# Reordering of the two shared MISC PSUM banks between the output projection, the y transposes and the query/key products, with matching slot moves on TensorE, ScalarE and VectorE

A Trainium2 kernel in raw Bass, reviewed for correctness before it was run.

## The reference

~~~python
import numpy as np
import jax
import jax.numpy as jnp
def _softmax(x, axis=-1):
    return jax.nn.softmax(x, axis=axis)
def _gelu(x):
    return jax.nn.gelu(x, approximate=True)
def _silu(x):
    return jax.nn.silu(x)
def _sigmoid(x):
    return jax.nn.sigmoid(x)
def _layernorm(x, axis=-1, eps=1e-05):
    m = jnp.mean(x, axis=axis, keepdims=True)
    v = jnp.var(x, axis=axis, keepdims=True)
    return (x - m) / jnp.sqrt(v + eps)
def _scatter_add(tgt, idx, src, axis=0):
    return tgt.at[idx].add(src)
def _segment_sum(src, seg, n):
    return jax.ops.segment_sum(src, seg, n)
kernel_name = 'mk_adj_resnorm_d2_adj_r2_705a81'
def setup_inputs(seed: int=0):
    np.random.seed(seed)
    _w = jnp.asarray
    def _rec_inputs():
        import jax
        import jax.numpy as jnp
        _gk = jax.random.key(seed)
        x = -0.0003929 + 0.9999 * jax.random.normal(jax.random.fold_in(_gk, 1), (16, 512, 256), jnp.float32)
        _a = jax.random.bernoulli(jax.random.fold_in(_gk, 2), 0.0078125, (512, 512))
        _a = jnp.logical_or(_a, jnp.swapaxes(_a, -1, -2))
        _a = jnp.logical_or(_a, jnp.eye(512, dtype=bool))
        _af = _a.astype(jnp.float32)
        _af = _af * jax.random.uniform(jax.random.fold_in(_gk, 3), (512, 512), jnp.float32, 0.05, 1)
        adj = _af
        return (x, adj)
    x, adj = _rec_inputs()
    def _L0_gnn_setup():
        import jax, jax.numpy as jnp
        import numpy as np
        B, N, F_IN, F_OUT = (16, 1024, 256, 256)
        key = jax.random.key(seed)
        k1, k2, k3 = jax.random.split(key, 3)
        x = jax.random.normal(k1, (B, N, F_IN), dtype=jnp.float32)
        adj = jax.random.uniform(k2, (N, N), dtype=jnp.float32)
        bound = np.sqrt(6.0 / F_OUT)
        weight = jax.random.uniform(k3, (F_IN, F_OUT), dtype=jnp.float32, minval=-bound, maxval=bound)
        bias = jnp.zeros((F_OUT,), dtype=jnp.float32)
        return {'x': x, 'adj': adj, 'weight': weight, 'bias': bias}
    _L0_gnn_all = _L0_gnn_setup()
    _L0_gnn_in = {k: v for k, v in _L0_gnn_all.items() if k in ('weight', 'bias')}
    del _L0_gnn_all
    def _L1_gnn_setup():
        import jax, jax.numpy as jnp
        import numpy as np
        B, N, D, H = (16, 1025, 256, 8)
        LN_EPS = 1e-05
        def _make_mask(key, n):
            n_proto = n - 1
            adj = jax.random.bernoulli(key, 0.03, (n_proto, n_proto)).astype(jnp.float32)
            adj = jnp.clip(adj + adj.T + jnp.eye(n_proto, dtype=jnp.float32), 0.0, 1.0)
            mask = jnp.zeros((n, n), dtype=jnp.float32)
            mask = mask.at[0, :].set(1.0).at[:, 0].set(1.0)
            mask = mask.at[1:, 1:].set(adj)
            return mask
        key = jax.random.key(seed)
        ks = jax.random.split(key, 7)
        s = 1.0 / np.sqrt(D)
        return {'x': jax.random.normal(ks[0], (B, N, D), dtype=jnp.float32), 'w_qkv': jax.random.uniform(ks[1], (D, 3 * D), dtype=jnp.float32, minval=-s, maxval=s), 'w_proj': jax.random.uniform(ks[2], (D, D), dtype=jnp.float32, minval=-s, maxval=s), 'b_proj': jnp.zeros((D,), dtype=jnp.float32), 'ln_gamma': jnp.ones((D,), dtype=jnp.float32), 'ln_beta': jnp.zeros((D,), dtype=jnp.float32), 'attn_mask': _make_mask(ks[3], N)}
    _L1_gnn_all = _L1_gnn_setup()
    _L1_gnn_in = {k: v for k, v in _L1_gnn_all.items() if k in ('w_qkv', 'w_proj', 'b_proj', 'ln_gamma', 'ln_beta')}
    del _L1_gnn_all
    return {'x': x, 'adj': adj, 'L0_gnn_weight': _L0_gnn_in['weight'], 'L0_gnn_bias': _L0_gnn_in['bias'], 'L1_gnn_w_qkv': _L1_gnn_in['w_qkv'], 'L1_gnn_w_proj': _L1_gnn_in['w_proj'], 'L1_gnn_b_proj': _L1_gnn_in['b_proj'], 'L1_gnn_ln_gamma': _L1_gnn_in['ln_gamma'], 'L1_gnn_ln_beta': _L1_gnn_in['ln_beta']}
def reference(x, adj, L0_gnn_weight, L0_gnn_bias, L1_gnn_w_qkv, L1_gnn_w_proj, L1_gnn_b_proj, L1_gnn_ln_gamma, L1_gnn_ln_beta):
    import jax
    import jax.numpy as jnp
    def _L0_gnn_ref(x, adj, weight, bias):
        import jax, jax.numpy as jnp
        import numpy as np
        B, N, F_IN, F_OUT = (16, 1024, 256, 256)
        deg = adj.sum(axis=1)
        deg_inv_sqrt = jnp.where(deg > 0, jax.lax.rsqrt(deg), 0.0)
        norm_adj = adj * deg_inv_sqrt[:, None] * deg_inv_sqrt[None, :]
        support = jnp.einsum('bni,io->bno', x, weight)
        output = jnp.einsum('nm,bmo->bno', norm_adj, support)
        return output + bias
    def _L1_gnn_ref(x, w_qkv, w_proj, b_proj, ln_gamma, ln_beta, attn_mask):
        import jax, jax.numpy as jnp
        import numpy as np
        B, N, D, H = (16, 1025, 256, 8)
        LN_EPS = 1e-05
        def _make_mask(key, n):
            n_proto = n - 1
            adj = jax.random.bernoulli(key, 0.03, (n_proto, n_proto)).astype(jnp.float32)
            adj = jnp.clip(adj + adj.T + jnp.eye(n_proto, dtype=jnp.float32), 0.0, 1.0)
            mask = jnp.zeros((n, n), dtype=jnp.float32)
            mask = mask.at[0, :].set(1.0).at[:, 0].set(1.0)
            mask = mask.at[1:, 1:].set(adj)
            return mask
        b, n, d = x.shape
        hd = d // H
        scale = hd ** (-0.5)
        qkv = (x @ w_qkv).reshape(b, n, 3, H, hd).transpose(2, 0, 3, 1, 4)
        q, k, v = (qkv[0], qkv[1], qkv[2])
        attn = jnp.einsum('bhnd,bhmd->bhnm', q, k) * scale
        attn = jnp.where(attn_mask[None, None] == 0, -jnp.inf, attn)
        attn = jax.nn.softmax(attn, axis=-1)
        o = jnp.einsum('bhnm,bhmd->bhnd', attn, v).transpose(0, 2, 1, 3).reshape(b, n, d)
        o = o @ w_proj + b_proj
        mu = jnp.mean(o, axis=-1, keepdims=True)
        var = jnp.mean(jnp.square(o - mu), axis=-1, keepdims=True)
        ln = (o - mu) * jax.lax.rsqrt(var + LN_EPS) * ln_gamma + ln_beta
        return o + ln
    x = _layernorm(x + _L0_gnn_ref(x, adj, L0_gnn_weight, L0_gnn_bias), axis=-1)
    x = _layernorm(x + _L1_gnn_ref(x, L1_gnn_w_qkv, L1_gnn_w_proj, L1_gnn_b_proj, L1_gnn_ln_gamma, L1_gnn_ln_beta, adj), axis=-1)
    return x
_drawn_inputs = setup_inputs
def setup_inputs(seed=0):
    import zlib
    import numpy as np
    out = dict(_drawn_inputs(seed))
    spreads = {'L0_gnn_bias': (0.0, 0.1),
     'L1_gnn_b_proj': (0.0, 0.1),
     'L1_gnn_ln_gamma': (1.0, 0.2),
     'L1_gnn_ln_beta': (0.0, 0.1)}
    factors = {}
    for name, (base, spread) in spreads.items():
        noise = np.random.default_rng([zlib.crc32(name.encode()), seed]).standard_normal(out[name].shape)
        drawn = base * np.exp(spread * noise) if base else spread * noise
        out[name] = jnp.asarray(drawn.astype(out[name].dtype))
    for name, factor in factors.items():
        out[name] = (out[name] * factor).astype(out[name].dtype)
    return out
~~~

## The kernel before

This version passed the check below.

Parts that the change does not touch are left out, as marked.

~~~python
import concourse.bass as bass
from concourse import mybir
from contextlib import ExitStack
def gcn_attention_resnorm_kernel(nc: bass.Bass, x, adj, w_gcn, b_gcn, w_qkv, w_proj, b_proj, ln_gamma, ln_beta, out):
    f32, f32r, bf16, i32 = mybir.dt.float32, mybir.dt.float32r, mybir.dt.bfloat16, mybir.dt.int32
    ALU, ACT, AX = mybir.AluOpType, mybir.ActivationFunctionType, mybir.AxisListType
    B, N, D = x.shape
    P = 128
    T = N // P
    C = D // P
    HD = 32
    G = C
    J = P // HD
    H = G * J
    SCALE = float(HD) ** -0.5
    EPS = 1e-5
    NEG = -1e30
    KS = 3 * HD
    KC = KS + 2
    SLOTS = 16
    QUAD = J * T
    TILES = G * QUAD
    UNITS = TILES // 2
    ST_BANKS = 3
    MS_RING, PT_RING = 4, 4
    LN1_STEPS, LN2_STEPS = 12, 34
    LOADS = 3 * 16
    x_v = x.rearrange("b (t p) i -> b p t i", p=P)
    out_v = out.rearrange("b (t p) i -> b p t i", p=P)
    def minus(b, k):
        return b - k if isinstance(b, int) else (b[0], b[1] - k)
    def live(b):
        return not isinstance(b, int) or 0 <= b < B
    def parity(b):
        return (b if isinstance(b, int) else b[1]) % 2
    def index(b):
        return b if isinstance(b, int) else b[0] * 2 + b[1]
    def upto(per, b, k):
        return per * b + k if isinstance(b, int) else b[0] * (2 * per) + (per * b[1] + k)
    def clipped(per, b, k):
        return min(upto(per, b, k), per * B) if isinstance(b, int) else upto(per, b, k)
    def upto_parity(per, b, k):
        return per * (b // 2) + k if isinstance(b, int) else b[0] * per + (per * (b[1] // 2) + k)
    def wait(eng, sem, value):
        if not isinstance(value, int) or value > 0:
            eng.wait_ge(sem, value)
    with ExitStack() as ctx:
        def sb(name, shape, dt=f32):
            return ctx.enter_context(nc.sbuf_tensor(name, shape, dt))
        def sem(name):
            return ctx.enter_context(nc.semaphore(name))
# ... lines 52 to 89 left out
        ps = ctx.enter_context(nc.psum_tensor("ps", [P, 8, N], f32))
        ST, SA, AV, MISC = 0, 3, 5, 6
# ... lines 92 to 95 left out
        adj_t_made, row_t_made, const_step, consts_made = (
            sem(n) for n in ("adj_t_made", "row_t_made", "const_step", "consts_made"))
        z_sum, gcn_sum, yt_made, qk_sum, v_sum, proj_sum = (
            sem(n) for n in ("z_sum", "gcn_sum", "yt_made", "qk_sum", "v_sum", "proj_sum"))
        sa_made, ct_made, st_made, av_made = (sem(n) for n in ("sa_made", "ct_made", "st_made", "av_made"))
        z_hi_set, r_set, yt_hi_set, qk_hi_set, v_set, o_set = (
            sem(n) for n in ("z_hi_set", "r_set", "yt_hi_set", "qk_hi_set", "v_set", "o_set"))
        row_exp, ln_sum_set, p_exp, ot_hi_set = (
            sem(n) for n in ("row_exp", "ln_sum_set", "p_exp", "ot_hi_set"))
        ln1_root, ln2_root = sem("ln1_root"), sem("ln2_root")
        x_hi_set, x_split, z_lo_set, yt_lo_set, qk_lo_set, ot_lo_set = (
            sem(n) for n in ("x_hi_set", "x_split", "z_lo_set", "yt_lo_set", "qk_lo_set", "ot_lo_set"))
        row_max, c_step, c_rows_set, ln1_step, y_set, ln2_step, res_set = (
            sem(n) for n in ("row_max", "c_step", "c_rows_set", "ln1_step", "y_set", "ln2_step", "res_set"))
# ... lines 110 to 119 left out
        def ahead(eng, value):
            return value if isinstance(value, int) else eng.to_reg(value)
        def score_tile(k):
            return k // QUAD, k % QUAD // J, k % J
# ... lines 124 to 132 left out
        def unit_of_slot(i, s):
            return (i, s - 12) if s >= 12 else (minus(i, 1), s + 4)
        @block.sync
        def _(sp):
# ... lines 137 to 144 left out
            def load_x(b, h):
                if live(b):
                    free = ahead(sp, upto(T, b, 2 * h))
                    sp.wait_ge(adj_loaded, 16)
                    wait(sp, x_split, free)
                    sp.dma_start(x_raw[:, :, :], x_v[index(b)][:, 2 * h:2 * h + 2, :]).then_inc(x_loaded, 16)
            def load_c(b, g):
                if live(b):
                    sp.wait_ge(c_rows_set, upto(G, b, g + 1))
                    for n in range(2):
                        row = q_stack[parity(b)][KS + n:KS + n + 1, g * J:(g + 1) * J, :]
                        sp.dma_start(row.rearrange("o j (t p) -> o (j t) p", p=P).bitcast(f32),
                                     c_rows[n * QUAD:(n + 1) * QUAD, :].bitcast(f32)).then_inc(c_loaded[g], 16)
            def load_stack(b, g, which):
                if live(b):
                    split = ahead(sp, upto(2 * G, b, 2 * g + which + 1))
                    free = ahead(sp, upto(2 * UNITS, minus(b, 2), (g + 1) * 2 * UNITS // G))
                    sp.wait_ge(qk_lo_set, split)
                    wait(sp, st_made, free)
                    stack = (q_stack, k_stack)[which][parity(b)]
                    done = (q_loaded, k_loaded)[which][parity(b)][g]
                    parts = ((stage_hi, stage_lo, stage_hi), (stage_hi, stage_hi, stage_lo))[which]
                    for n, part in enumerate(parts):
                        sp.dma_start(stack[n * HD:(n + 1) * HD, g * J:(g + 1) * J, :].bitcast(f32),
                                     part[:, which, :].bitcast(f32)).then_inc(done, 16)
            def store(b):
                if live(b):
# ... lines 172 to 175 left out
            def step(i):
                load_x(minus(i, -2), 0)
                load_c(minus(i, 1), 1)
                load_x(minus(i, -2), 1)
                load_stack(minus(i, -1), 0, 0)
                load_stack(minus(i, -1), 0, 1)
                load_c(i, 0)
                load_stack(minus(i, -1), 1, 0)
                load_stack(minus(i, -1), 1, 1)
                store(minus(i, 2))
            run(sp, step)
            sp.wait_ge(stored, 16 * B)
        @block.tensor
        def _(pe):
# ... lines 190 to 206 left out
            pe.wait_ge(ones_made, 5)
            def aggregate(b, c, half):
                if live(b):
                    if half == 0:
                        wait(pe, qk_lo_set, upto(2 * G, minus(b, 1), c + 3))
                    if c == 0:
                        pe.wait_ge(x_split, upto(T, b, 2 * half + 2))
                    cols = slice(c * P, (c + 1) * P)
                    terms = [(p, q) for t in (2 * half, 2 * half + 1)
                             for p, q in ((x_hi[:, t, cols], at_hi[:, t, :]), (x_lo[:, t, cols], at_hi[:, t, :]),
                                          (x_hi[:, t, cols], at_lo[:, t, :]))]
                    for n, (p, q) in enumerate(terms):
                        last = nc.tensor.matmul(ps[:, misc_bank(c), :], p, q, start=half == 0 and n == 0,
                                                stop=half == 1 and n == len(terms) - 1)
                    if half == 1:
                        last.then_inc(z_sum, 1)
            def gcn(b, t):
                if live(b):
                    h, n = t // 2, t % 2
                    if n == 0:
                        pe.wait_ge(z_lo_set, upto(C, b, C))
                    rows, dst = slice(t * P, (t + 1) * P), ps[:, misc_bank(h), n * D:(n + 1) * D]
                    nc.tensor.matmul(dst, bias_sel[:, :], bias_rows[:, 0, :], start=True, stop=False)
                    nc.tensor.matmul(dst, ident_r[:, :], x_hi[:, t, :], start=False, stop=False)
                    nc.tensor.matmul(dst, ident_r[:, :], x_lo[:, t, :], start=False, stop=False)
                    last = split_sum(dst, [((z_hi[:, c, rows], z_lo[:, c, rows]), (wg_hi[:, c, :], wg_lo[:, c, :]))
                                           for c in range(C)], first=False)
                    if n == 1:
                        last.then_inc(gcn_sum, 1)
            def transpose_y(b, c):
                if live(b):
                    wait(pe, v_set, upto(2, minus(b, 1), c + 1))
                    wait(pe, o_set, upto(2, minus(b, 3), c + 1))
                    if c == 0:
                        pe.wait_ge(y_set, upto(T, b, T))
                    for t in range(T):
                        last = nc.tensor.transpose(ps[:, misc_bank(c), t * P:(t + 1) * P],
                                                   y[:, parity(b), t, c * P:(c + 1) * P], ident[:, :])
                    last.then_inc(yt_made, 1)
            def queries_keys(b, g, which):
                if live(b):
                    if g == 0 and which == 0:
                        pe.wait_ge(yt_lo_set, upto(C, b, C))
                    if g:
                        pe.wait_ge(qk_lo_set, upto(2 * G, b, which + 1))
                    cols = slice(which * D + g * P, which * D + (g + 1) * P)
                    split_sum(ps[:, misc_bank(2 * g + which), :],
                              [((wq_hi[:, c, cols], wq_lo[:, c, cols]), (yt_hi[:, c, :], yt_lo[:, c, :]))
                               for c in range(C)]).then_inc(qk_sum, 1)
            def values(b, h):
                if live(b):
                    pe.wait_ge(qk_lo_set, upto(2 * G, b, h + 3))
                    pe.wait_ge(r_set, clipped(2, minus(b, -1), h + 1))
                    for n in range(2):
                        rows = slice((2 * h + n) * P, (2 * h + n + 1) * P)
                        last = split_sum(ps[:, misc_bank(h), n * D:(n + 1) * D],
                                         [((yt_hi[:, c, rows], yt_lo[:, c, rows]),
                                           (wq_hi[:, c, 2 * D:3 * D], wq_lo[:, c, 2 * D:3 * D])) for c in range(C)])
                    last.then_inc(v_sum, 1)
            def project(b, h):
                if live(b):
                    wait(pe, o_set, upto(2, minus(b, 1), h + 1))
                    pe.wait_ge(v_set, clipped(2, minus(b, -2), h + 1))
                    if h == 0:
                        pe.wait_ge(ot_lo_set, upto(G, b, G))
                    for n in range(2):
                        rows, dst = slice((2 * h + n) * P, (2 * h + n + 1) * P), ps[:, misc_bank(h), n * D:(n + 1) * D]
                        nc.tensor.matmul(dst, bias_sel[:, :], bias_rows[:, 1, :], start=True, stop=False)
                        last = split_sum(dst, [((ot_hi[:, c, rows], ot_lo[:, c, rows]), (wp_hi[:, c, :], wp_lo[:, c, :]))
                                               for c in range(C)], first=False)
                    last.then_inc(proj_sum, 1)
            def wait_turn(b, turn):
                before = turn - 2
                if before == 4:
                    wait(pe, c_rows_set, upto(G, minus(b, 1), 2))
                elif before == 21:
                    wait(pe, c_rows_set, upto(G, b, 1))
                else:
                    tile = before if before < 4 else before - 1 if before < 21 else before - 2
                    value = upto(TILES, b, tile + 1)
                    wait(pe, row_max, min(value, TILES * B) if isinstance(value, int) else value)
            def score(b, k):
                if live(b):
                    g, t, j = score_tile(k)
                    if k % QUAD == 0:
                        pe.wait_ge(q_loaded[parity(b)][g], upto_parity(LOADS, b, LOADS))
                        pe.wait_ge(k_loaded[parity(b)][g], upto_parity(LOADS, b, LOADS))
                    turn = k if k < 4 else k + 1 if k < 20 else k + 2
                    wait_turn(b, turn)
                    nc.tensor.matmul(ps[:, SA + turn % 2, :], q_stack[parity(b)][0:KS, g * J + j, t * P:(t + 1) * P],
                                     k_stack[parity(b)][0:KS, g * J + j, :], start=True, stop=True).then_inc(sa_made, 1)
            def transpose_c(b, g):
                if live(b):
                    turn = (21, 4)[g]
                    pe.wait_ge(c_step, upto(3 * G, b, 3 * g + 3))
                    wait_turn(minus(b, -g), turn)
                    nc.tensor.transpose(ps[0:2 * QUAD, SA + turn % 2, 0:P],
                                        c_parts[:, g, :, :].rearrange("p h c -> p (h c)").bitcast(f32),
                                        ident[:, :]).then_inc(ct_made, 1)
            def score_t(b, u):
                if live(b):
                    g, m, p = u // (2 * T), u // 2 % T, u % 2
                    if u % (2 * T) == 0:
                        pe.wait_ge(c_loaded[g], upto(32, b, 32))
                    for n in range(2):
                        h = g * J + 2 * p + n
                        bank, before = st_bank(u, n)
                        wait(pe, p_exp, upto(2 * UNITS, b, before + 1))
                        nc.tensor.matmul(ps[:, bank, :], k_stack[parity(b)][0:KC, h, m * P:(m + 1) * P],
                                         q_stack[parity(b)][0:KC, h, :], start=True, stop=True).then_inc(st_made, 1)
            def weigh(b, g, m):
                if live(b):
                    if m == 0:
                        wait(pe, ot_lo_set, upto(G, b, g))
                        pe.wait_ge(v_set, upto(2, b, 2))
                    pe.wait_ge(p_masked, upto(UNITS, b, g * 2 * T + 2 * m + 2))
                    for j in range(J):
                        u = 2 * m + j // 2
                        h = g * J + j
                        last = nc.tensor.matmul(ps[j * HD:(j + 1) * HD, AV, :], v[:, parity(b), m, h * HD:(h + 1) * HD],
                                                pt[:, u % PT_RING, j % 2, :], start=m == 0, stop=m == T - 1)
                    last.then_inc(av_made, 1)
            def step(i):
                first, front, back = minus(i, -2), minus(i, -1), minus(i, 2)
                for s in range(SLOTS):
                    score_t(*unit_of_slot(i, s))
                    score(i, 2 * s)
                    score(i, 2 * s + 1)
                    if s % 2 == 1:
                        n = (s - 15) % 16 // 2
                        weigh(i if s == 15 else minus(i, 1), n // T, n % T)
                    if s == 0:
                        values(i, 1)
                    if s in (1, 2):
                        project(back, s - 1)
                    if s == 3:
                        transpose_y(front, 0)
                        transpose_y(front, 1)
                    if 4 <= s < 8:
                        queries_keys(front, (s - 4) // 2, s % 2)
                    if 8 <= s < 12:
                        aggregate(first, (s - 8) // 2, s % 2)
                    if s in (13, 14):
                        gcn(first, 2 * s - 26)
                        gcn(first, 2 * s - 25)
                    if s == 15:
                        values(front, 0)
                    if s == 1:
                        transpose_c(minus(i, 1), 1)
                    if s == 9:
                        transpose_c(i, 0)
            run(pe, step)
        @block.scalar
        def _(act):
            act.wait_ge(deg_step, 3)
            nc.scalar.activation(deg_root[:, :], deg[:, :], ACT.Sqrt).then_inc(root_made, 1)
            nc.scalar.preload_act_table_set("natural_log_exp_and_others")
            def z_hi_part(b, c):
                if live(b):
                    act.wait_ge(z_sum, upto(C, b, c + 1))
                    nc.scalar.activation(z_hi[:, c, :], ps[:, misc_bank(c), :], ACT.Copy).then_inc(z_hi_set, 1)
            def yt_hi_part(b, c):
                if live(b):
                    act.wait_ge(yt_made, upto(C, b, c + 1))
                    nc.scalar.activation(yt_hi[:, c, :], ps[:, misc_bank(c), :], ACT.Copy).then_inc(yt_hi_set, 1)
            def qk_hi(b, g, which):
                if live(b):
                    act.wait_ge(qk_sum, upto(2 * G, b, 2 * g + which + 1))
                    loaded = (q_loaded, k_loaded)[which]
                    if g:
                        act.wait_ge(loaded[parity(b)][0], upto_parity(LOADS, b, LOADS))
                    else:
                        wait(act, loaded[1 - parity(b)][G - 1], upto_parity(LOADS, minus(b, 1), LOADS))
                    nc.scalar.activation(stage_hi[:, which, :], ps[:, misc_bank(2 * g + which), :], ACT.Copy,
                                         scale=(SCALE, 1.0)[which]).then_inc(qk_hi_set, 1)
            def v_copy(b, h):
                if live(b):
                    act.wait_ge(v_sum, upto(2, b, h + 1))
                    nc.scalar.activation(v[:, parity(b), 2 * h:2 * h + 2, :], ps[:, misc_bank(h), :], ACT.Copy).then_inc(v_set, 1)
            def o_copy(b, h):
                if live(b):
                    act.wait_ge(proj_sum, upto(2, b, h + 1))
                    wait(act, ln2_step, upto(LN2_STEPS, minus(b, 1), 21))
                    nc.scalar.activation(o[:, 2 * h:2 * h + 2, :], ps[:, misc_bank(h), :], ACT.Copy).then_inc(o_set, 1)
            def r_copy(b, h):
                if live(b):
                    act.wait_ge(gcn_sum, upto(2, b, h + 1))
                    wait(act, yb_set, upto(2, minus(b, 2), h + 1))
                    nc.scalar.activation(y[:, parity(b), 2 * h:2 * h + 2, :], ps[:, misc_bank(h), :],
                                         ACT.Copy).then_inc(r_set, 1)
            def ot_round(b, g):
                if live(b):
                    act.wait_ge(av_made, upto(G * T, b, (g + 1) * T))
                    wait(act, proj_sum, upto(2, b, 0))
                    nc.scalar.activation(ot_hi[:, g, :], ps[:, AV, :], ACT.Copy).then_inc(ot_hi_set, 1)
            def exp_t(b, u):
                if live(b):
                    for n in range(2):
                        act.wait_ge(st_made, upto(2 * UNITS, b, 2 * u + n + 1))
                        if n == 0:
                            wait(act, av_made, upto(G * T, b, (u - PT_RING) // 2 + 1))
                        nc.scalar.activation(pt[:, u % PT_RING, n, :], ps[:, st_bank(u, n)[0], :],
                                             ACT.Exp).then_inc(p_exp, 1)
            def exp_row(b, k):
                if live(b):
                    act.wait_ge(row_max, upto(TILES, b, k + 1))
                    col = slice(column(k), column(k) + 1)
                    nc.scalar.activation(neg_s[:, k % MS_RING, :], neg_s[:, k % MS_RING, :], ACT.Exp, bias=neg_max[:, parity(b), col],
                                         scale=-1.0, accum_out=sums[:, col]).then_inc(row_exp, 1)
            def ln_sum(b, g):
                if live(b):
                    act.wait_ge(row_exp, upto(TILES, b, (g + 1) * QUAD))
                    cols = slice(g * QUAD, (g + 1) * QUAD)
                    nc.scalar.activation(ln_sums[:, cols], sums[:, cols], ACT.Ln).then_inc(ln_sum_set, 1)
            def inverse_root(b, n):
                if live(b):
                    step_sem, root_sem, steps, k, per, at = (
                        (ln1_step, ln1_root, LN1_STEPS, 9, 2, 0), (ln2_step, ln2_root, LN2_STEPS, 9, 4, 0),
                        (ln2_step, ln2_root, LN2_STEPS, 31, 4, 2))[n]
                    act.wait_ge(step_sem, upto(steps, b, k))
                    nc.scalar.activation(root[n][:, :], var_eps[n][:, :], ACT.Ln).then_inc(root_sem, 1)
                    act.wait_ge(root_sem, upto(per, b, at + 1))
                    nc.scalar.activation(root[n][:, :], root[n][:, :], ACT.Exp, scale=-0.5).then_inc(root_sem, 1)
            def step(i):
                first, front, last, back = minus(i, -2), minus(i, -1), minus(i, 1), minus(i, 2)
                for s in range(SLOTS):
                    exp_row(i if s else last, (2 * s - 2) % TILES)
                    if s in (0, 1):
                        v_copy(i, s)
                    if s in (2, 3):
                        o_copy(back, s - 2)
                    if s == 4:
                        yt_hi_part(front, 0)
                        yt_hi_part(front, 1)
                    if 5 <= s < 9:
                        qk_hi(front, (s - 5) // 2, (s - 5) % 2)
                    if s in (14, 15):
                        r_copy(first, s - 14)
                    if s in (6, 14):
                        ot_round(last, (s - 6) // 8)
                    exp_row(i if s else last, (2 * s - 1) % TILES)
                    if s in (10, 12):
                        z_hi_part(first, (s - 10) // 2)
                    if s == 1:
                        inverse_root(front, 0)
                    if s == 6:
                        inverse_root(back, 1)
                    if s == 14:
                        inverse_root(back, 2)
                    exp_t(*unit_of_slot(i, s))
                    if s == 0:
                        ln_sum(last, 1)
                    if s == 8:
                        ln_sum(i, 0)
            run(act, step)
        @block.vector
        def _(dve):
            deg_n, const_n = [0], [0]
            def deg_link(ins):
                deg_n[0] += 1
                ins.then_inc(deg_step, 1)
                dve.wait_ge(deg_step, deg_n[0])
            dve.wait_ge(adj_loaded, 16)
            deg_link(nc.vector.reduce_sum(d_inv[:, :], adj_raw, axis=AX.X))
            deg_link(nc.vector.tensor_scalar(deg_pos[:, :], d_inv[:, :], 0.0, None, ALU.is_gt))
            deg_link(nc.vector.tensor_scalar_max(deg[:, :], d_inv[:, :], 1e-30))
            nc.vector.tensor_scalar(negmask[:, :, :], adj_raw, 0.0, NEG, ALU.is_equal, ALU.mult)
# ... lines 474 to 502 left out
            nc.vector.tensor_copy(ident_r[:, :], ident[:, :])
            dve.wait_ge(adj_t_made, 1)
            nc.vector.tensor_scalar(keep_t[:, :, :], ps[:, 0:4, :], 0.0, None, ALU.not_equal)
            dve.wait_ge(row_t_made, 1)
            for m in range(T):
                nc.vector.tensor_scalar(at_hi[:, m, :], ps[:, 4 + m, :], d_inv[:, m:m + 1], None,
                                        ALU.mult).then_inc(const_step, 1)
                const_n[0] += 1
                dve.wait_ge(const_step, const_n[0])
                made = nc.vector.scalar_tensor_tensor(at_lo[:, m, :], ps[:, 4 + m, :], d_inv[:, m:m + 1],
                                                      at_hi[:, m, :].bitcast(f32), ALU.mult, ALU.subtract)
            made.then_inc(consts_made, 1)
            def split_x(b, t):
                if live(b):
                    if t == 0:
                        wait(dve, gcn_sum, upto(2, b, 0))
                    if t % 2 == 0:
                        dve.wait_ge(x_loaded, upto(32, b, 8 * t + 16))
                    raw = x_raw[:, t % 2, :]
                    nc.vector.tensor_copy(x_hi[:, t, :], raw).then_inc(x_hi_set, 1)
                    dve.wait_ge(x_hi_set, upto(T, b, t + 1))
                    nc.vector.tensor_tensor(x_lo[:, t, :], raw, x_hi[:, t, :].bitcast(f32),
                                            ALU.subtract).then_inc(x_split, 1)
            def remainder(lo, hi, bank):
                return nc.vector.tensor_tensor(lo, ps[:, bank, :], hi.bitcast(f32), ALU.subtract)
            def z_lo_part(b, c):
                if live(b):
                    dve.wait_ge(z_hi_set, upto(C, b, c + 1))
                    remainder(z_lo[:, c, :], z_hi[:, c, :], misc_bank(c)).then_inc(z_lo_set, 1)
            def yt_lo_part(b, c):
                if live(b):
                    dve.wait_ge(yt_hi_set, upto(C, b, c + 1))
                    remainder(yt_lo[:, c, :], yt_hi[:, c, :], misc_bank(c)).then_inc(yt_lo_set, 1)
            def qk_lo(b, g, which):
                if live(b):
                    dve.wait_ge(qk_hi_set, upto(2 * G, b, 2 * g + which + 1))
                    nc.vector.scalar_tensor_tensor(stage_lo[:, which, :], ps[:, misc_bank(2 * g + which), :], (SCALE, 1.0)[which],
                                                   stage_hi[:, which, :].bitcast(f32), ALU.mult,
                                                   ALU.subtract).then_inc(qk_lo_set, 1)
            def ot_lo_part(b, g):
                if live(b):
                    dve.wait_ge(ot_hi_set, upto(G, b, g + 1))
                    remainder(ot_lo[:, g, :], ot_hi[:, g, :], AV).then_inc(ot_lo_set, 1)
            def c_column(b, g):
                if live(b):
                    dve.wait_ge(ln_sum_set, upto(G, b, g + 1))
                    cols = slice(g * QUAD, (g + 1) * QUAD)
                    nc.vector.tensor_tensor(c_col[:, :], neg_max[:, parity(b), cols], ln_sums[:, cols],
                                            ALU.subtract).then_inc(c_step, 1)
                    dve.wait_ge(c_step, upto(3 * G, b, 3 * g + 1))
                    nc.vector.tensor_copy(c_parts[:, g, 0, :], c_col[:, :]).then_inc(c_step, 1)
                    dve.wait_ge(c_step, upto(3 * G, b, 3 * g + 2))
                    nc.vector.tensor_tensor(c_parts[:, g, 1, :], c_col[:, :], c_parts[:, g, 0, :].bitcast(f32),
                                            ALU.subtract).then_inc(c_step, 1)
            def c_row_copy(b, g):
                if live(b):
                    dve.wait_ge(ct_made, upto(G, b, g + 1))
                    wait(dve, c_loaded[1 - g], upto(32, b, 32 * g))
                    turn = (21, 4)[g]
                    nc.vector.tensor_copy(c_rows[:, :], ps[0:2 * QUAD, SA + turn % 2, 0:P]).then_inc(c_rows_set, 1)
            def mask_and_max(b, k):
                if live(b):
                    g, t, j = score_tile(k)
                    made, free = ahead(dve, upto(TILES, b, k + 1)), ahead(dve, upto(TILES, b, k - MS_RING + 1))
                    dve.wait_ge(consts_made, 1)
                    dve.wait_ge(sa_made, made)
                    wait(dve, row_exp, free)
                    nc.vector.tensor_tensor_reduce(
                        out=neg_s[:, k % MS_RING, :], in0=ps[:, SA + (k if k < 4 else k + 1 if k < 20 else k + 2) % 2, :],
                        in1=negmask[:, t, :], scale=-1.0, scalar=3e38, op0=ALU.add, op1=ALU.min,
                        accum_out=neg_max[:, parity(b), column(k):column(k) + 1]).then_inc(row_max, 1)
# ... lines 574 to 607 left out
            def ln2_stats(b, h):
                if live(b):
                    dve.wait_ge(o_set, upto(2, b, h + 1))
                    tile_stats(1, ln2_step, o[:, :, :], (2 * h, 2 * h + 1))
                    if h == 1:
# ... lines 613 to 616 left out
            def ln2_add(b, h):
                if live(b):
                    if h == 0:
                        wait(dve, stored, upto(16, b, 0))
                    for n in range(2):
                        t = 2 * h + n
                        nc.vector.scalar_tensor_tensor(res[:, t, :], o[:, t, :], mean_var[1][:, t, 0:1], gamma[:, :],
                                                       ALU.subtract, ALU.mult).then_inc(ln2_step, 1)
                    for n in range(2):
                        t = 2 * h + n
                        dve.wait_ge(ln2_step, upto(LN2_STEPS, b, 12 + 5 * h + n + 1))
                        nc.vector.scalar_tensor_tensor(res[:, t, :], res[:, t, :], rstd[1][:, t:t + 1], o[:, t, :],
                                                       ALU.mult, ALU.add).then_inc(ln2_step, 1)
            def ln2_residual(b, h):
                if live(b):
                    dve.wait_ge(ln2_step, upto(LN2_STEPS, b, 16 + 5 * h))
                    dve.wait_ge(yb_set, upto(2, b, h + 1))
                    tiles = slice(2 * h, 2 * h + 2)
                    nc.vector.tensor_tensor(res[:, tiles, :], res[:, tiles, :], yb[:, parity(b), tiles, :],
                                            ALU.add).then_inc(ln2_step, 1)
            def ln3_stats(b):
                if live(b):
                    dve.wait_ge(ln2_step, upto(LN2_STEPS, b, 22))
                    tile_stats(2, ln2_step, res[:, :, :], range(T))
                    finish_stats(2, ln2_step, LN2_STEPS, b, 22 + T)
            def ln3_finish(b):
                if live(b):
                    newton(2, ln2_step, LN2_STEPS, b, 31, ln2_root, upto(4, b, 4))
                    for t in range(T):
                        nc.vector.tensor_scalar(res[:, t, :], res[:, t, :], mean_var[2][:, t, 0:1], rstd[2][:, t:t + 1],
                                                ALU.subtract, ALU.mult).then_inc(res_set, 1)
            def step(i):
                first, front, last, back = minus(i, -2), minus(i, -1), minus(i, 1), minus(i, 2)
                for s in range(SLOTS):
                    if s == 4:
                        yt_lo_part(front, 0)
                        yt_lo_part(front, 1)
                    if 5 <= s < 9:
                        qk_lo(front, (s - 5) // 2, (s - 5) % 2)
                    if s == 1:
                        c_column(last, 1)
                    if s == 9:
                        c_column(i, 0)
                    if s == 2:
                        c_row_copy(last, 1)
                    if s == 10:
                        c_row_copy(i, 0)
                    if s in (6, 14):
                        ot_lo_part(last, (s - 6) // 8)
                    mask_and_max(i, 2 * s)
                    mask_and_max(i, 2 * s + 1)
                    if s in (10, 12):
                        z_lo_part(first, (s - 10) // 2)
                    if s in (15, 0):
                        ln1_stats(first if s else front, s // 15 ^ 1)
                    if s == 2:
                        ln1_finish(front)
                    if s in (3, 5):
                        ln2_stats(back, s // 4)
                    if s == 7:
                        ln2_rstd(back)
                    if s in (8, 10):
                        ln2_add(back, s // 2 - 4)
                    if s in (9, 11):
                        ln2_residual(back, s // 2 - 4)
                    if s == 13:
                        ln3_stats(back)
                    if s == 15:
                        ln3_finish(back)
                    if s in (1, 3, 6, 7):
                        split_x(minus(i, -2), (1, 3, 6, 7).index(s))
            run(dve, step)
        @block.gpsimd
        def _(pool):
# ... lines 691 to 709 left out
            def add_beta(b, h):
                if live(b):
                    if h == 0:
                        pool.wait_ge(y_set, upto(T, b, T))
                    wait(pool, ln2_step, upto(LN2_STEPS, minus(b, 2), 17 + 5 * h))
                    tiles = slice(2 * h, 2 * h + 2)
                    nc.gpsimd.tensor_tensor(yb[:, parity(b), tiles, :], y[:, parity(b), tiles, :],
# ... lines 717 to 723 left out
_INS = ['x', 'adj', 'L0_gnn_weight', 'L0_gnn_bias', 'L1_gnn_w_qkv', 'L1_gnn_w_proj', 'L1_gnn_b_proj',
        'L1_gnn_ln_gamma', 'L1_gnn_ln_beta']
def kernel(**inputs):
# ... lines 727 to 732 left out
    for name in _INS:
        a = _np.ascontiguousarray(inputs[name])
        arrays[f"in_{name}"] = a
        args.append(nc.dram_tensor(f"in_{name}", a.shape, _mybir.dt.from_np(a.dtype), kind="ExternalInput").ap())
    shape = arrays["in_x"].shape
    args.append(nc.dram_tensor("out_0", shape, _mybir.dt.float32, kind="ExternalOutput").ap())
# ... lines 739 to 742 left out
~~~

## The change

The change re-sequences the work that shares the two MISC PSUM banks within one pipeline step. The transpose of y's second feature half now takes bank 7 right after the values, and the second half of the output projection follows it at slot 4 instead of slot 2. Query/key products and their hi/lo evacuations move one slot later. The semaphore waits are rewritten so that each bank's new user waits for the reader that precedes it.

~~~diff
--- before.py
+++ after.py
@@ -234,12 +234,13 @@
                     if n == 1:
                         last.then_inc(gcn_sum, 1)
             def transpose_y(b, c):
                 if live(b):
-                    wait(pe, v_set, upto(2, minus(b, 1), c + 1))
-                    wait(pe, o_set, upto(2, minus(b, 3), c + 1))
-                    if c == 0:
+                    if c == 1:
+                        wait(pe, v_set, upto(2, minus(b, 1), 2))
                         pe.wait_ge(y_set, upto(T, b, T))
+                    else:
+                        wait(pe, o_set, upto(2, minus(b, 3), 1))
                     for t in range(T):
                         last = nc.tensor.transpose(ps[:, misc_bank(c), t * P:(t + 1) * P],
                                                    y[:, parity(b), t, c * P:(c + 1) * P], ident[:, :])
                     last.then_inc(yt_made, 1)
@@ -248,8 +249,10 @@
                     if g == 0 and which == 0:
                         pe.wait_ge(yt_lo_set, upto(C, b, C))
                     if g:
                         pe.wait_ge(qk_lo_set, upto(2 * G, b, which + 1))
+                    elif which:
+                        wait(pe, o_set, upto(2, minus(b, 3), 2))
                     cols = slice(which * D + g * P, which * D + (g + 1) * P)
                     split_sum(ps[:, misc_bank(2 * g + which), :],
                               [((wq_hi[:, c, cols], wq_lo[:, c, cols]), (yt_hi[:, c, :], yt_lo[:, c, :]))
                                for c in range(C)]).then_inc(qk_sum, 1)
@@ -264,10 +267,15 @@
                                            (wq_hi[:, c, 2 * D:3 * D], wq_lo[:, c, 2 * D:3 * D])) for c in range(C)])
                     last.then_inc(v_sum, 1)
             def project(b, h):
                 if live(b):
-                    wait(pe, o_set, upto(2, minus(b, 1), h + 1))
-                    pe.wait_ge(v_set, clipped(2, minus(b, -2), h + 1))
+                    if h == 0:
+                        wait(pe, o_set, upto(2, minus(b, 1), 1))
+                        pe.wait_ge(v_set, clipped(2, minus(b, -2), 1))
+                    else:
+                        wait(pe, o_set, upto(2, minus(b, 1), 2))
+                        pe.wait_ge(v_set, clipped(2, minus(b, -2), 2))
+                        pe.wait_ge(yt_lo_set, clipped(C, minus(b, -3), 1))
                     if h == 0:
                         pe.wait_ge(ot_lo_set, upto(G, b, G))
                     for n in range(2):
                         rows, dst = slice((2 * h + n) * P, (2 * h + n + 1) * P), ps[:, misc_bank(h), n * D:(n + 1) * D]
@@ -336,15 +344,15 @@
                         n = (s - 15) % 16 // 2
                         weigh(i if s == 15 else minus(i, 1), n // T, n % T)
                     if s == 0:
                         values(i, 1)
-                    if s in (1, 2):
-                        project(back, s - 1)
+                    if s in (1, 4):
+                        project(back, s // 4)
                     if s == 3:
+                        transpose_y(front, 1)
                         transpose_y(front, 0)
-                        transpose_y(front, 1)
-                    if 4 <= s < 8:
-                        queries_keys(front, (s - 4) // 2, s % 2)
+                    if 5 <= s < 9:
+                        queries_keys(front, (s - 5) // 2, (s - 5) % 2)
                     if 8 <= s < 12:
                         aggregate(first, (s - 8) // 2, s % 2)
                     if s in (13, 14):
                         gcn(first, 2 * s - 26)
@@ -366,9 +374,9 @@
                     act.wait_ge(z_sum, upto(C, b, c + 1))
                     nc.scalar.activation(z_hi[:, c, :], ps[:, misc_bank(c), :], ACT.Copy).then_inc(z_hi_set, 1)
             def yt_hi_part(b, c):
                 if live(b):
-                    act.wait_ge(yt_made, upto(C, b, c + 1))
+                    act.wait_ge(yt_made, upto(C, b, C - c))
                     nc.scalar.activation(yt_hi[:, c, :], ps[:, misc_bank(c), :], ACT.Copy).then_inc(yt_hi_set, 1)
             def qk_hi(b, g, which):
                 if live(b):
                     act.wait_ge(qk_sum, upto(2 * G, b, 2 * g + which + 1))
@@ -432,15 +440,15 @@
                 for s in range(SLOTS):
                     exp_row(i if s else last, (2 * s - 2) % TILES)
                     if s in (0, 1):
                         v_copy(i, s)
-                    if s in (2, 3):
-                        o_copy(back, s - 2)
+                    if s in (2, 5):
+                        o_copy(back, s // 5)
                     if s == 4:
+                        yt_hi_part(front, 1)
                         yt_hi_part(front, 0)
-                        yt_hi_part(front, 1)
-                    if 5 <= s < 9:
-                        qk_hi(front, (s - 5) // 2, (s - 5) % 2)
+                    if 6 <= s < 10:
+                        qk_hi(front, (s - 6) // 2, s % 2)
                     if s in (14, 15):
                         r_copy(first, s - 14)
                     if s in (6, 14):
                         ot_round(last, (s - 6) // 8)
@@ -530,9 +538,9 @@
                     dve.wait_ge(z_hi_set, upto(C, b, c + 1))
                     remainder(z_lo[:, c, :], z_hi[:, c, :], misc_bank(c)).then_inc(z_lo_set, 1)
             def yt_lo_part(b, c):
                 if live(b):
-                    dve.wait_ge(yt_hi_set, upto(C, b, c + 1))
+                    dve.wait_ge(yt_hi_set, upto(C, b, C - c))
                     remainder(yt_lo[:, c, :], yt_hi[:, c, :], misc_bank(c)).then_inc(yt_lo_set, 1)
             def qk_lo(b, g, which):
                 if live(b):
                     dve.wait_ge(qk_hi_set, upto(2 * G, b, 2 * g + which + 1))
@@ -648,12 +656,12 @@
             def step(i):
                 first, front, last, back = minus(i, -2), minus(i, -1), minus(i, 1), minus(i, 2)
                 for s in range(SLOTS):
                     if s == 4:
+                        yt_lo_part(front, 1)
                         yt_lo_part(front, 0)
-                        yt_lo_part(front, 1)
-                    if 5 <= s < 9:
-                        qk_lo(front, (s - 5) // 2, (s - 5) % 2)
+                    if 6 <= s < 10:
+                        qk_lo(front, (s - 6) // 2, s % 2)
                     if s == 1:
                         c_column(last, 1)
                     if s == 9:
                         c_column(i, 0)
~~~

## The check

The check is the build for the chip, then a run in the instruction-level simulator with its race detector on. The run must end, and the outputs must be finite and agree with the reference within bounds. The ways it can end:

A. it passes
B. a data race: two accesses to the same memory (SBUF, PSUM or DRAM) that nothing orders, a PSUM bank conflict among them
C. a semaphore race: a wait that different increments can meet, or an increment or clear that is not ordered with a wait and can change what the wait sees
D. deadlock or hang: instructions wait on each other for ever, whether the build finds the cycle, the simulator stops, or the run times out
E. NaN or inf turns up in an output or on the way
F. wrong values: finite, but they differ from the reference by more than the check allows
G. a read of memory that was never written or still holds another tile's data, or an access out of bounds
H. the build refuses the kernel: no space, an operand or instruction that the hardware rules do not allow, or a check of the builder such as low-precision accumulation
I. the chip stops the program with an error

## The review, before the run

`misc_bank` is not shown. Its uses (`2 * g + which`, `c`, `h`) fit banks 6 and 7 by parity, and that is assumed here. In step i, front = i+1, back = i-2 and first = i+2.

**Bank 7 order is now values(i,1), transpose_y(front,1), project(back,1), queries_keys(front,0,1), (1,1), aggregate c=1.**
- transpose_y(front,1) waits `v_set` for `upto(2, minus(b, 1), 2)` = 2i+2, which is v_copy(i,1). At i = -1 that value is 0 and is skipped. The bank's last user is then gcn(0,2..3), and the `y_set` wait covers it because ln1 needs both r_copies.
- project(back,1) waits `yt_lo_set` for `clipped(C, minus(b, -3), 1)` = 2(i+1)+1. VectorE now issues part 1 first, so the first increment of the batch is the bank 7 reader. yt_lo waits for yt_hi, so ScalarE's read is covered too. In the epilogue the value clips to 2B, which is reached.
- queries_keys(front,0,1) gains `wait(pe, o_set, upto(2, minus(b, 3), 2))` = 2·back+2, which is o_copy(back,1). For front < 3 there is no projection, and the earlier `yt_lo_set` wait for both parts covers the transpose.

**Bank 6 order is values(i,0), project(back,0), transpose_y(front,0), queries_keys(front,0,0), (1,0), aggregate c=0.**
- project(back,0) waits for v_copy(i,0).
- transpose_y(front,0) waits `o_set` for 2·back+1. It has lost its own `v_set` and `y_set` waits. It follows c=1 on the same engine, and c=1 waits for 2i+2 v_copies and all of y. This also covers i < 2, where no projection ran.
- queries_keys(front,0,0) waits for both yt_lo parts.

**Reversed counts.** `yt_made`, `yt_hi_set` and `yt_lo_set` all increment for c=1 first. Both consumers wait for `upto(C, b, C - c)`, so c=1 needs 1 and c=0 needs 2. TensorE, ScalarE and VectorE issue in the same order. A missed reversal on one engine would have been the likely fault, and there is none.

**Buffers.**
- yt_hi and yt_lo are single-buffered. Their last readers, values(i,1), precede the transposes on TensorE and are confirmed by `v_set`.
- ot_hi and ot_lo are read later now, by project(back,1) at slot 4. ot_round(last,0) at slot 6 waits `proj_sum` for 2(i-1) = 2·back+2, so both projections are done.
- o is still guarded by `ln2_step` 21 of the previous batch.
- stage_hi reuse still waits on q_loaded/k_loaded. Group 0 lands after qk_lo at slots 6 and 7, and its consumers sit at slots 8 and 9.

**Indices.** TensorE slots 5..8 give (0,0),(0,1),(1,0),(1,1). ScalarE and VectorE slots 6..9 with `s % 2` give the same sequence.

**Deadlock (least trusted).**
- TensorE slot 4 project(back,1) needs VectorE's yt_lo(front,1) at the start of slot 4. That needs ScalarE slot 4 and TensorE slot 3. The slot 3 transposes need v_copy(i,1) from ScalarE slot 1 and o_copy(back,0) from slot 2.
- ScalarE slot 5 o_copy(back,1) follows exp_row(i,8). That needs mask_and_max(i,8), whose score TensorE issues in slot 4 before the projection.
- VectorE slot 5 ln2_stats(back,1) was not moved. It needs that o_copy, and its own masks need only TensorE slot 5 and ScalarE slot 4. inverse_root(back,1) at ScalarE slot 6 comes after it.
- At TensorE slot 8, queries_keys(front,1,1) precedes aggregate(first,0,0). The aggregate needs qk_lo_set 4·front+3 from the start of VectorE slot 8, so from ScalarE slot 8, TensorE slot 7 and the group 0 DMA. That DMA sits ahead of `load_c(i, 0)` in the sync queue.
- VectorE slot 9 now runs qk_lo(front,1,1) before c_column(i,0). It needs TensorE slot 8 only, while transpose_c(i,0) is in TensorE slot 9. No cycle is found.

**Accumulation and numerics.** The bank 6 aggregate group is open over slots 8 and 9, and nothing else writes bank 6 while it is open. The second `start=True` in a projection bank comes after its first half is complete, as before. The arithmetic is unchanged.

**Build.** The new dynamic waits have the same form as existing ones, and TensorE's count of them is the same.

Chances: A 93%, B 2.5%, C 0.5%, D 2.5%, E 0.2%, F 0.7%, G 0.2%, H 0.3%, I 0.1%.

Forecast: A

## The result

The version passed the check.

## Which parts matter

Each of these was run through the same check:

- the change without its part at lines 238 to 242 (from `wait(pe, v_set, upto(2, minus(b, 1), c + 1))`) of the kernel before: failed with a data race ("RaceCondition: Single-core race (core 0) / WRITE(y) without proper synchronization with prior op READ(y) which is PE instruction #93, but this WRITE is only synchronized with PE instructions through #74. / Prior Instruction I-520 :  PE Matmult out=[dt.float32@ps_set+3584:[[4096, 128], [1, 128]]] in=[dt.float32@ident_set:[[128, 128], [1, 128]], dt.float32@y_set+128:[[2048, 128], [1, 128]]] start_tensor_calc=True stop_tensor_calc=True is_transpose=True tile_size=(128, 128) tile_position=(0, 0) ")
- the change without its part at lines 268 to 346 (from `wait(pe, o_set, upto(2, minus(b, 1), h + 1))`) of the kernel before: failed with a data race ("PsumBankConflict: PSUM bank conflict (core 0): Activation READ(ps) and the earlier PE WRITE(ps) both use PSUM bank 6, partitions 0-31, and nothing orders them: the earlier instruction is PE instruction #93 and engine Activation is only synchronized with PE instructions through #74. Two engines may not access one 2048-byte PSUM bank within the same 32-partition quadrant at the same time, reads included and whether or not their bytes overlap (here partitions 0-127 on PE and 0-127 on Activation): the bank is one single-ported RAM per partition and the hardw")
- the change without its part at lines 370 to 370 (from `act.wait_ge(yt_made, upto(C, b, c + 1))`) of the kernel before: passed the check

## Why

The run settles that the whole change passes. Of the three parts left out one at a time, two proved necessary with the rest in place.

**y before the first transpose.** TensorE issues `transpose_y(front, 1)` before `transpose_y(front, 0)`. The `y_set` wait therefore moved to the `c == 1` branch, where it covers both transposes through TensorE's program order.

With the old waits restored, c=1 runs with no `y_set` wait, and that run failed with a race on y. The quoted read is at `y_set+128` and the output at `ps_set+3584`. That is column 128 and bank 3584/512 = 7, so it is c=1, t=0, and `misc_bank(1)` is 7.

The write was ordered only through PE #74, and the read is #93. If `split_sum` issues three products per pair (its body is left out), gcn for t = 2 and 3 takes 2 × (3 + 6) = 18 instructions. #74 is then the last gcn matmul of h=0, #75 to #92 are h=1, and #93 is batch 0's first transpose. This fits `r_copy(0, 0)` as the writer, since it waits only for `gcn_sum` 1.

The same old waits hold a second fault. In code order, `transpose_y(front, 1)` at slot 3 comes before `project(back, 1)` at slot 4. The old c=1 wait asks `o_set` for 2·back+2, which needs that later projection. From b = 3 TensorE would wait for its own later work. The race was reported first, so this hang was not run.

**Bank 6 under transpose_y(front, 0).** The new c=0 branch waits only for `o_set`, so it leans on c=1 going first. The second run put back TensorE's old order and the old projection waits. The report names ScalarE reading bank 6 while PE #93 writes it, with #74 the last ordered. By the same count, #93 is now c=0's first transpose, and the read fits `r_copy(0, 0)`. Nothing at that point had waited for y, hence nothing for r_copy.

**Bank 7 under project(back, 1).** `pe.wait_ge(yt_lo_set, clipped(C, minus(b, -3), 1))` equals 2(i+1)+1. VectorE issues part 1 first, so that increment means the bank 7 remainder is done. Its wait on `yt_hi_set` covers ScalarE's read as well. In the last trips the value clips to 32 and the `v_set` and `o_set` waits order the bank. This wait was never left out by itself: not run.

**Bank 7 under queries_keys(front, 0, 1).** `wait(pe, o_set, upto(2, minus(b, 3), 2))` makes it wait for o_copy(back, 1). Leaving it out was not run.

**The reversed count in yt_hi_part.** Restoring `c + 1` passed. ScalarE still takes c=1 first and then waits for 2b+2, so both transposes are done. The later wait for 2b+1 is already met. Both transposes sit in TensorE slot 3 before anything that needs this copy, so no cycle arises. `C - c` releases the first copy earlier and is not needed for correctness. The opposite slip, c=0 first with a wait for 2b+1, would let it read bank 6 after only c=1's increment: not run.

**Buffers kept longer.** project(back, 1) now reads ot_hi and ot_lo at slot 4. The unchanged `wait(act, proj_sum, upto(2, b, 0))` in `ot_round(last, 0)` asks for 2(i-1) = 2·back+2, so the overwrite waits for both projections.

**Not settled.** The second run removed projection waits, transposes' order and slots together. It does not separate them.

## On a chip

The pass does not show what the new slot order gains in time, for which nothing is shown. On silicon a missed order on these banks is not arbitrated: the Trainium skill, page "PSUM — Partial Sum Buffer", says two engines on one bank and quadrant at the same time raise `PSUM_COLLISION`, with wrong reads or dropped writes. The case for the chip therefore rests on the semaphore waits in the code and on the issue order of each engine, not on the slot distances.

## The review in hindsight

The forecast was right. The step that the failing runs bear on most was following the wait that c=0 gave up: "It has lost its own `v_set` and `y_set` waits. It follows c=1 on the same engine, and c=1 waits for 2i+2 v_copies and all of y." Both failing runs undo part of this arrangement: one takes the `y_set` wait from the transpose that goes first, the other puts c=0 first again.

One statement needs narrowing: "A missed reversal on one engine would have been the likely fault". Read as issue order, it stands. It does not hold for every count: the run that left only the reversed count out of `yt_hi_part` passed. The issue order on ScalarE shows why without a run: c=1 comes first and `c + 1` then asks for the full count, so the old number only waits longer. A mismatch of this kind races where it lets a read go ahead on too low a count, and this one does not.

The assumption that `misc_bank` alternates between 6 and 7 was marked as such. The quoted offset 3584 confirms bank 7 for c=1, and the second failure fits bank 6 for c=0.

## What to carry to other kernels

When two steps on one engine swap places, check that every wait shared by the pair moved to the step that now goes first; here, old waits with the new order raced on y, and the new waits with the old order raced on a PSUM bank. When a counting semaphore's producers are reordered, ask for each consumer whether its number is too low or merely too high: a number that is too high may cost no more than time, as in the passing run, but it hangs if the missing increment depends on the waiter or never comes. Check also that no moved step waits for a result of work now placed after it on its own engine.
